# A change to a kernel

A Trainium2 kernel in raw Bass. Each change is traced through the code before it is run; then its result is given, and at the end why.

## The inputs

From the reference program:

~~~python
kernel_name = 'mk_conv_preact_d1_conv_nchw256_20b66c'
_drawn_inputs = setup_inputs
def setup_inputs(seed: int = 0):
    np.random.seed(seed)
    _w = jnp.asarray
    def _rec_inputs():
        import jax
        import jax.numpy as jnp
        _gk = jax.random.key(seed)
        x = -2.928e-05 + 0.1 * jax.random.normal(jax.random.fold_in(_gk, 1), (4, 256, 64, 64), jnp.float32)
        return x
    x = _rec_inputs()
    def _L0_conv_setup():
        import jax, jax.numpy as jnp
        import numpy as np
        B, C, H, W = (4, 256, 64, 64)
        CI = C // 2
        EPS = 1e-05
        key = jax.random.key(seed)
        ks = jax.random.split(key, 3)
        return {'x': jax.random.normal(ks[0], (B, C, H, W), dtype=jnp.float32) * 0.1, 'g_w': jax.random.normal(ks[1], (CI, C), dtype=jnp.float32) * 0.05, 'g_b': jnp.zeros((CI,), dtype=jnp.float32), 'W_w': jax.random.normal(ks[2], (C, CI), dtype=jnp.float32) * 0.05, 'W_b': jnp.zeros((C,), dtype=jnp.float32), 'gamma': jnp.ones((C,), dtype=jnp.float32), 'beta': jnp.zeros((C,), dtype=jnp.float32)}
    _L0_conv_all = _L0_conv_setup()
    _L0_conv_in = {k: v for k, v in _L0_conv_all.items() if k in ('g_w', 'g_b', 'W_w', 'W_b', 'gamma', 'beta', )}
    del _L0_conv_all
    return {
        "x": x,
        "L0_conv_g_w": _L0_conv_in["g_w"],
        "L0_conv_g_b": _L0_conv_in["g_b"],
        "L0_conv_W_w": _L0_conv_in["W_w"],
        "L0_conv_W_b": _L0_conv_in["W_b"],
        "L0_conv_gamma": _L0_conv_in["gamma"],
        "L0_conv_beta": _L0_conv_in["beta"],
    }
def setup_inputs(seed=0):
    import zlib
    import numpy as np
    out = dict(_drawn_inputs(seed))
    spreads = {'L0_conv_g_b': (0.0, 0.1),
     'L0_conv_W_b': (0.0, 0.1),
     'L0_conv_gamma': (1.0, 0.2),
     'L0_conv_beta': (0.0, 0.1)}
    factors = {}
    for name, (base, spread) in spreads.items():
        noise = np.random.default_rng([zlib.crc32(name.encode()), seed]).standard_normal(out[name].shape)
        drawn = base * np.exp(spread * noise) if base else spread * noise
        out[name] = jnp.asarray(drawn.astype(out[name].dtype))
    for name, factor in factors.items():
        out[name] = (out[name] * factor).astype(out[name].dtype)
    return out
~~~

## The kernel

This version passes the check below. Parts that the changes do not touch are left out, as marked.

~~~python
from contextlib import ExitStack
import concourse.bass as bass
from concourse import mybir
F32 = mybir.dt.float32
F32R = mybir.dt.float32r
ALU = mybir.AluOpType
ACT = mybir.ActivationFunctionType
AX = mybir.AxisListType
P = 128
B, C, N = 4, 256, 4096
CI = 128
K = C // P
W = 512
NB = N // W
T = W // P
TPB = NB * T
TILES = NB * TPB
GROUP = 8
GN_EPS, BN_EPS = 1e-5, 1e-5
SLOTS = 10
ROW_SLOT = 9
X_SLOT = 4
LBUFS = 1
HIS, LOS = 3, 2
# ... lines 25 to 42 left out
PRODUCT_NO = {jct: s for s, jct in enumerate(PRODUCTS)}
# ... lines 44 to 63 left out
LEFT = [p for p in range(TILES) if tile(p)[3]]
NLEFT = len(LEFT)
RIGHT = [p for p in range(TILES) if not tile(p)[3]]
LEFT_NO = {p: w for w, p in enumerate(LEFT)}
RIGHT_NO = {p: n for n, p in enumerate(RIGHT)}
LAST_LEFT = {max(p for p in LEFT if p // TPB == j): j for j in range(1, NB)}
LEFT_OF = {j: [w for w, p in enumerate(LEFT) if p // TPB == j] for j in range(1, NB)}
BEGIN_AT = {LEFT[LEFT_OF[j][0]] - 2: j for j in range(1, NB)}
assert all(s > LEFT[LEFT_OF[j - 1][-1]] for s, j in BEGIN_AT.items() if j > 1)
SELF = [p for p in LEFT if (tile(p)[0] in (2, 3, 4) and tile(p)[1] >= max(2, tile(p)[0] - 1)) or tile(p)[:2] == (5, 5)]
SELF_AT = {p: min(w for w, q in enumerate(LEFT) if q > p + 3) for p in SELF}
SPLIT = [p for p in range(TILES) if not tile(p)[3] or p in SELF]
SPLIT_NO = {p: n for n, p in enumerate(SPLIT)}
NSPLIT = len(SPLIT)
assert NSPLIT % LOS == 0
HI_BUF = [n % HIS for n in range(NSPLIT)]
HI_BEFORE = [max(q for q in range(n - 2 * HIS, n) if HI_BUF[q % NSPLIT] == HI_BUF[n]) for n in range(NSPLIT)]
# ... lines 81 to 84 left out
ADDS_AT = [[w for w in range(NLEFT) if add_step(w) == p] for p in range(TILES)]
def left_done(v):
    return LEFT[max(v, LEFT_OF[LEFT[v] // TPB][2])] + 1
IN_PSUM = [p for p in range(TILES) if not tile(p)[3]]
PSUM_NO = {p: n for n, p in enumerate(IN_PSUM)}
def last_use(u):
    j, c = CHUNKS[u]
    return j * TPB + ORDER[j].index((c, T - 1))
def plan_products():
    at = {}
    for j in range(1, NB):
# ... lines 96 to 98 left out
        more = [s for s in steps if tile(s)[3]]
        lack = n - len(where)
        if lack > 0:
            where = sorted(where + [more[q * len(more) // lack] if more else steps[-1] for q in range(lack)])
# ... lines 103 to 124 left out
ROWS_STEP = {j: max(MERGE_STEP[j] + 1, LEFT[LEFT_OF[j - 1][-1]] - 5 if j > 5 else 0) for j in range(1, NB)}
# ... lines 126 to 129 left out
def plan_exps():
    at = {}
    for j, c in CHUNKS:
        if turned_self(j, c):
            continue
        merged = MERGE_STEP[j] + 2 if j else FIRST_EXP
        for t in range(T):
            step = j * TPB + ORDER[j].index((c, 0)) - 7 + t
# ... lines 138 to 143 left out
assert all(s < j * TPB - LAG for j, s in MERGE_STEP.items())
EXPS_AT = {s: [x for x in PRODUCTS if EXP_STEP.get(x) == s] for s in range(FIRST_EXP, TILES)}
EXP_NO = {x: n for n, x in enumerate(x for s in range(FIRST_EXP, TILES) for x in EXPS_AT[s])}
# ... lines 147 to 149 left out
SPILLS = {k: [u for u, (j, c) in enumerate(CHUNKS) if c > j and SLOT[u] == k] for k in range(SLOTS)}
LAST_IN_SLOT = {k: max(u for u in range(len(CHUNKS)) if SLOT[u] == k) for k in range(SLOTS)}
assert LEFT_NO[last_use(LAST_IN_SLOT[X_SLOT])] >= LEFT_OF[NB - 4][2]
X_STEP = [last_use(LAST_IN_SLOT[X_SLOT + c // 2]) + 1 + c % 2 for c in range(NB)]
STATS_STEP = [X_STEP[c] + lag for c, lag in enumerate((6, 7, 9, 11, 6, 7, 5, 8))]
assert all(s >= X_STEP[c] + 5 for c, s in enumerate(STATS_STEP)) and STATS_STEP == sorted(STATS_STEP)
# ... lines 156 to 159 left out
XN_OF = {s: c for c, s in enumerate(XN_STEP)}
STATS_OF = {s: c for c, s in enumerate(STATS_STEP)}
NEXT_AT, NEXT_TO = XN_STEP[0] + 6, TILES - 18
NEXT_PRODUCTS = {NEXT_AT + q * (NEXT_TO - NEXT_AT) // (T * NB - 1): x for q, x in enumerate(PRODUCTS[:T * NB])}
assert XN_STEP[0] > max(PRODUCT_STEP.values()) + 1 and len(NEXT_PRODUCTS) == T * NB and len(STATS_OF) == NB
assert max(NEXT_PRODUCTS) + 1 < TILES + FIRST_EXP
INVERT_AT, TAKE_AT, SCALE_AT, WY_AT = 0, 1, 2, (5, 9)
# ... lines 167 to 171 left out
assert all(s > p for s, (c, h) in NEXT_G_AT.items() for p in range(TILES) if tile(p)[1] <= c)
# ... lines 173 to 178 left out
def plan_buffers():
# ... lines 180 to 182 left out
    buf, before, step = [], [], []
    for w, p in enumerate(LEFT):
        if turned_self(*tile(p)[:2]):
# ... lines 186 to 188 left out
            continue
# ... lines 190 to 192 left out
        opened = (tile(p)[1] * TPB + ORDER[tile(p)[1]].index((tile(p)[0], 0)) + 1) if k >= LBUFS and held[k] is None else 0
# ... lines 194 to 198 left out
LOADS = {k: [w for w in range(NLEFT) if LEFT_BUF[w] == k] for k in range(NBUFS)}
assert all(EXP_STEP[tile(LEFT[w])[1], tile(LEFT[w])[0], 0] < LEFT[LEFT_BEFORE[w]] - LAG
           for w in range(NLEFT) if LEFT_BEFORE[w] is not None)
SPARE_LAST = {c: max(w for w in range(NLEFT) if LEFT_BUF[w] is not None and LEFT_BUF[w] >= LBUFS
                     and SPARE_ROWS[LEFT_BUF[w] - LBUFS][1] == c) for c in NEXT_G}
SLOT_USE = [last_use(LAST_IN_SLOT[k]) for k in range(SLOTS)]
SPILLS_AT = {}
for _u, (_j, _c) in enumerate(CHUNKS):
    if _c > _j:
        SPILLS_AT.setdefault(TAKE_STEP.get((_j, _c, T - 1), -1), []).append(_u)
MAXROW_AT = {min(max(ROWS_STEP[j] + 2, LEFT[LEFT_OF[j - 1][-1]] - 1 if j > 1 else 0), LEFT[LEFT_OF[j][0]] - LAG - 1): j
             for j in range(1, NB)}
AHEAD = {s: min(w for w, p in enumerate(LEFT) if p > s + 6) for s in range(GROUP_AT + 2, max(NEXT_G_AT) + 1)}
FQ = 4
# ... lines 213 to 219 stand in the diff
def plan_final():
    at, free = {}, FIN_FROM
    step = (FIN_TO - FIN_FROM) / (3 * FQ)
    for n, piece in enumerate(FIN_ORDER):
        at[FIN_FROM + int(step * (n if n < 2 * FQ else 2 * FQ + (n - 2 * FQ) / 2))] = piece
    return at
FIN_AT |= plan_final()
G_HALF = (NB - 1) * TPB + ORDER[NB - 1].index((NB // 2 - 1, T - 1))
ROW_USED = {row: max(LEFT[w] for w in range(NLEFT) if LEFT_BUF[w] is not None and LEFT_BUF[w] >= LBUFS
                     and SPARE_ROWS[LEFT_BUF[w] - LBUFS] == row) for row in SPARE_ROWS}
LATE_FREE = {(False, 2, q): max(ROW_USED[0, 2 * q], ROW_USED[0, 2 * q + 1]) + 1 for q in range(FQ - 1)} | \
    {(True, 3, 0): max(ROW_USED[1, c] for c in range(2 * K)) + 1, (True, 3, 2): G_HALF + 1}
# ... lines 232 to 255 stand in the diff
        jj, i = divmod(s, TPB)
        body = s >= HEAD
        if body and 0 < jj < NB - 1 and i == TPB - 1:
            order.append((0, "sum", jj, 0))
        if not body and i == INVERT_AT:
            order.append((0, "sum", NB - 1, 0))
        if i == INVERT_AT + 1:
            order.append((0, "inv", jj - 1 if body else NB - 1, 0))
        if s in G_AT and (body or more):
            order.append((int(not body), "g", G_AT[s], 0))
        if more and s in NEXT_G_AT:
            order.append((1, "g", *NEXT_G_AT[s]))
        if i in WY_AT:
            order.append((0, "wy", jj - 1 if body else NB - 1, WY_AT.index(i)))
        if body and s in COLS_OF:
            order.append((0, "cols", COLS_OF[s], 0))
        if body and s in ROWS_OF:
            order.append((0, "rows", ROWS_OF[s], 0))
        if more and s in AVERAGE_AT:
            order.append((1, "gn", 0, AVERAGE_AT[s]))
    return order
SHARED = {more: plan_shared(more) for more in (False, True)}
# ... lines 278 to 281 left out
def nonlocal_block(nc, x, wg, bg, ww, vec, out):
    spill = nc.dram_tensor("spill", [PAIRS, P, T, W], F32, kind="Internal").ap()
# ... lines 284 to 286 left out
    with ExitStack() as ctx:
# ... lines 288 to 291 left out
        def sem(name):
            return ctx.enter_context(nc.semaphore(name))
        with ExitStack() as scope:
# ... lines 295 to 300 left out
            phi = scoped("phi", [P, HIS, W])
            plo = scoped("plo", [P, LOS, W])
# ... lines 303 to 305 left out
        fy_d = sb("fy_d", [P, N])
        keep = sb("keep", [P, HIS + LOS, W])
        ring = sb("ring", [P, SLOTS - 1, T, W])
        xs = ring[:, X_SLOT:X_SLOT + 4, :, :].rearrange("p s t w -> p (s t) w")
        def xraw(c):
# ... lines 311 to 316 stand in the diff
                    return fy_d[:, k * FW:(k + 1) * FW].rearrange("p (a w) -> p a w", w=W)
                if q == 1:
                    return ring[:, NB, FC * k:FC * (k + 1), :]
                at = K * FC * (q - 2) + FC * k
                return gf[:, at:at + FC, :, :].rearrange("p c t i -> p c (t i)")
            return (fx_a, fx_b)[b][:, k, q * FW:(q + 1) * FW].rearrange("p (a w) -> p a w", w=W)
        fy = [ring[:, 0:2, :, :].rearrange("p s t w -> p (s t w)"),
              ring[:, 2:4, :, :].rearrange("p s t w -> p (s t w)"),
              fy_c]
        wraw = ring[:, 0, 0, 0:K * CI].rearrange("p (k c) -> p k c", k=K)
        colmax = sb("colmax", [P, NB - 1, W])
        gf = sb("gf", [P, NB, T, CI])
        lbuf = sb("lbuf", [P, LBUFS, W])
        lsb = sb("lsb", [P, W])
        maxrow = sb("maxrow", [P, W])
        yn = sb("yn", [P, W])
# ... lines 333 to 355 left out
        bnp = sb("bnp", [P, 4, K])
        shift = sb("shift", [P, B, K])
        bank = psum("bank", [P, 8, W])
# ... lines 359 to 361 left out
        lacc = bank[:, 6, :]
        sps = bank[:, 7, :]
# ... lines 364 to 404 left out
        left_added = sem("left_added")
        tile_used = sem("tile_used")
# ... lines 407 to 417 left out
        wy_counted = sem("wy_counted")
        bn_own = sem("bn_own")
        bn_var = sem("bn_var")
        bn_rstd = sem("bn_rstd")
        bn_ready = sem("bn_ready")
        fin_x = [sem(f"fin_x{b}") for b in range(B - 1)]
# ... lines 424 to 429 stand in the diff
        bias_taken = sem("bias_taken")
        fin_scaled = sem("fin_scaled")
        fin_added = sem("fin_added")
        fin_out = sem("fin_out")
        block = ctx.enter_context(nc.Block())
        def spill_count(n, u):
            mine = SPILLS[SLOT[u]]
            per = 32 if SLOT[u] == ROW_SLOT else 16
            return n * (per * len(mine)) + per * (mine.index(u) + 1)
        def slot_tile(u, t):
            if SLOT[u] == ROW_SLOT:
                return (fy_c, fy_d)[t // 2][:, t % 2 * W:(t % 2 + 1) * W]
            return ring[:, SLOT[u], t, :]
        def left_at(w):
# ... lines 444 to 447 left out
            if k < LBUFS:
                return lbuf[:, k, :]
            h, row = SPARE_ROWS[k - LBUFS]
            return (fy_c, fy_d)[h][:, row * W:(row + 1) * W]
        def pool_subs(b, w):
# ... lines 453 to 462 stand in the diff
            b, q, k, h, n = UNITS[u]
            return fx(b, k, q)[:, h:h + n, :]
        def y_home(b, j):
            return colmax[:, j, :] if b == B - 1 and j < NB - 1 else yn[:, :]
# ... lines 467 to 469 left out
        def _(sp):
            def load_x(n, c):
                cols = slice(c * W, (c + 1) * W)
                sp.dma_start(xraw(c), xd[bass.ds(n, 1), :, :, cols].rearrange("b p k n -> p (b k) n")
                             ).then_inc(x_in[c], 16)
            def send(n, u):
                sp.wait_ge(f_taken, n * NPROD + PRODUCT_NO[(*CHUNKS[u], T - 1)] + 1)
                if SLOT[u] == ROW_SLOT:
                    for h, rows in enumerate((fy_c, fy_d)):
                        sp.dma_start(spill[pair(*CHUNKS[u]), :, 2 * h:2 * h + 2, :],
                                     rows[:, 0:2 * W].rearrange("p (t w) -> p t w", w=W)).then_inc(spilled[ROW_SLOT], 16)
                else:
                    sp.dma_start(spill[pair(*CHUNKS[u])], ring[:, SLOT[u], :, :]).then_inc(spilled[SLOT[u]], 16)
            def load_left(b, w):
                j, i, r, _ = tile(LEFT[w])
                v = LEFT_BEFORE[w]
                if v is not None:
                    sp.wait_ge(tile_used, b * TILES + left_done(v))
                elif LEFT_BUF[w] < LBUFS:
                    sp.wait_ge(spilled[SLOT[CHUNK_NO[i, j]]], spill_count(b, CHUNK_NO[i, j]))
                else:
                    sp.wait_ge(tile_used, b * TILES + LOAD_STEP[w])
                sp.dma_start(left_at(w), spill[pair(i, j), :, r, :]).then_inc(loaded[LEFT_BUF[w]], 16)
            def store_y(b, j):
                sp.wait_ge(y_made, b * NB + j + 1)
                sp.dma_start(yd[bass.ds(b, 1), :, j * W:(j + 1) * W].rearrange("b p w -> p (b w)"), yn[:, :]
                             ).then_inc(y_stored, 16)
            def load_final(is_x, b, q):
                cols = slice(q * FW, (q + 1) * FW)
                if is_x:
                    for k in range(K):
                        sp.dma_start(fx(b, k, q), xd[b, :, k, cols].rearrange("p (a w) -> p a w", w=W)
                                     ).then_inc(fin_x[b] if b < B - 1 else fin_x_last[q], 16)
                else:
                    sp.dma_start(fy[b][:, cols], yd[b, :, cols]).then_inc(fin_y[b], 16)
            def step(b, s, more, tail=False):
                for c in range(NB):
                    if more and X_STEP[c] == s:
                        sp.wait_ge(tile_used, b * TILES + s)
                        load_x(b + 1, c)
                for w in range(NLEFT):
# ... lines 511 to 514 left out
                if more and s - 1 in NEXT_PRODUCTS:
# ... lines 516 to 519 left out
                if more and j >= 1 and i == SCALE_AT + LATE[j - 1] + 1:
                    store_y(b, j - 1)
                if tail and s == SCALE_AT + LATE[NB - 1] + 1:
                    store_y(b - 1, NB - 1)
                if not more and s in FIN_AT:
# ... lines 525 to 531 stand in the diff
                            sp.wait_ge(left_added, b * NLEFT + LEFT_OF[NB - 4 if is_x else NB - 2][-1] + 1)
                        if is_x and n == 0:
                            sp.wait_ge(f_made, B * NPROD)
                        if not is_x and n == 0:
                            sp.wait_ge(y_stored, (B - 1) * (16 * NB))
# ... lines 537 to 539 left out
            sp.dma_start(wraw, wg.rearrange("(k p) c -> p k c", p=P)).then_inc(consts_in, 16)
            sp.dma_start(wwt[:, :], ww).then_inc(consts_in, 16)
            sp.dma_start(bgc[:, :], bg).then_inc(consts_in, 16)
            sp.dma_start(vecs[:, :, :], vec).then_inc(consts_in, 16)
# ... lines 544 to 548 left out
                for s in range(HEAD, TILES):
                    step(b, s, True)
                for s in range(HEAD):
                    step(b + 1, s, True, tail=True)
            for s in range(HEAD, TILES):
# ... lines 554 to 566 stand in the diff
        def _(pool):
            def rstd(n):
                pool.wait_ge(gn_var, n + 1)
                nc.gpsimd.tensor_tensor(gst[:, 3, :], gst[:, 2, :], neghalf[:, :], ALU.pow).then_inc(gn_rstd, 1)
            def make_xl(n, c):
                cols = slice(c * W, (c + 1) * W)
# ... lines 573 to 579 left out
            def make_self_lo(b, p):
                n = SPLIT_NO[p]
                pool.wait_ge(hi_made, b * NSPLIT + n + 1)
                pool.wait_ge(tile_used, b * TILES + split_tile(n - LOS) + 1)
                nc.gpsimd.tensor_tensor(plo[:, n % LOS, :], left_at(LEFT_NO[p]), phi[:, HI_BUF[n], :].bitcast(F32),
                                        ALU.subtract).then_inc(self_lo_made, 1)
            def image(b, more):
                for c in range(len(NEXT_G), NB):
                    make_gl(b, c)
                for w in range(NLEFT):
                    if more and w == AHEAD[GROUP_AT + 4]:
                        rstd(b + 1)
                    for c in range(NB):
                        if more and w == AHEAD[XN_STEP[c] + 1]:
                            make_xl(b + 1, c)
                    for s, (c, h) in NEXT_G_AT.items():
                        if more and h == 1 and w == AHEAD[s]:
# ... lines 597 to 600 left out
                    if not more and w in VSUBS:
                        continue
                    j = tile(LEFT[w])[0]
                    if w == LEFT_OF[j][0]:
                        pool.wait_ge(maxrow_made, b * (NB - 1) + j)
                    if LEFT_BUF[w] is not None:
                        mine = LOADS[LEFT_BUF[w]]
                        pool.wait_ge(loaded[LEFT_BUF[w]], b * (16 * len(mine)) + 16 * (mine.index(w) + 1))
                    nc.gpsimd.tensor_tensor(left_at(w), left_at(w), maxrow[:, :],
# ... lines 610 to 625 left out
                make_xl(0, c)
            for c in NEXT_G:
                make_gl(0, c)
            for b in range(B - 1):
                image(b, True)
# ... lines 631 to 636 stand in the diff
                act.wait_ge(gn_rstd, n + 1)
                for k in range(K):
                    nc.scalar.activation(gst[:, 4, k:k + 1], gst[:, 0, k:k + 1], ACT.Identity, scale=gst[:, 3, k:k + 1]
                                         ).then_inc(gn_bias, 1)
            def make_xn(n, c):
                act.wait_ge(gn_bias, n * K + K)
                for k in range(1 if (n, c) == (0, 0) else K):
                    last = nc.scalar.activation(xraw(c)[:, k, :], xraw(c)[:, k, :], ACT.Identity,
                                                scale=gst[:, 3, k:k + 1], bias=gst[:, 4, k:k + 1])
                last.then_inc(xn_made, 1)
            def make_xh(n, c, first=False):
                cols = slice(c * W, (c + 1) * W)
# ... lines 649 to 652 left out
                nc.scalar.copy(xh[:, mine, cols], xraw(c)[:, mine, :]).then_inc(xh_made, 1)
            def make_gh(b, c, first=False):
                if not first:
                    if c in SPARE_LAST:
                        used = max([p for p in range(TILES) if tile(p)[1] == c] + [LEFT[SPARE_LAST[c]]])
                        act.wait_ge(tile_used, (b - 1) * TILES + used + 1)
                        act.wait_ge(left_added, (b - 1) * NLEFT + SPARE_LAST[c] + 1)
                    elif c == len(NEXT_G):
                        act.wait_ge(tile_used, b * TILES)
                        act.wait_ge(left_added, b * NLEFT)
                act.wait_ge(g_added, b * (2 * NB) + 2 * c + 2)
                nc.scalar.copy(gh[:, c, :, :], gf[:, c, :, :]).then_inc(gh_made, 1)
            def exp_right(b, j, c, t):
                u = CHUNK_NO[j, c]
                if (c, t) == FIRST_OF[j]:
                    act.wait_ge(max_made, b * NB + j + 1)
                    nc.scalar.activation(nmax[:, j % 3, :], rmax[:, j % 3, :], ACT.Identity, scale=-1.0
# ... lines 670 to 677 left out
            def take_maxrow(b, j):
                act.wait_ge(rows_made, b * (NB - 1) + j)
                if j > 1:
                    act.wait_ge(left_sub, pool_subs(b, LEFT_OF[j][0]))
                if b == B - 1 and VSUBS[0] < LEFT_OF[j][0]:
                    act.wait_ge(left_sub_v, sum(v < LEFT_OF[j][0] for v in VSUBS))
                nc.scalar.copy(maxrow[:, :], sps).then_inc(maxrow_made, 1)
            def exp_left(b, p):
                w = LEFT_NO[p]
                if b == B - 1 and w in VSUBS:
                    act.wait_ge(left_sub_v, VSUBS.index(w) + 1)
# ... lines 689 to 691 left out
            def begin_left(b, j):
                w = LEFT_OF[j][0]
                act.wait_ge(left_exp, b * NLEFT + w + 1)
# ... lines 695 to 698 left out
                nc.scalar.copy(lacc, left_at(w)).then_inc(left_begun, 1)
            def split_hi(b, p, first=False):
                if tile(p)[3]:
                    act.wait_ge(left_exp, b * NLEFT + LEFT_NO[p] + 1)
                else:
                    act.wait_ge(turned, b * (TILES - NLEFT) + RIGHT_NO[p] + 1)
                n = SPLIT_NO[p]
                if HI_BEFORE[n] >= 0 or not first:
                    act.wait_ge(tile_used, b * TILES + split_tile(HI_BEFORE[n]) + 1)
                nc.scalar.copy(phi[:, HI_BUF[n], :], whole(p)).then_inc(hi_made, 1)
            def take_left(b, j):
                act.wait_ge(left_added, b * NLEFT + LEFT_OF[j][-1] + 1)
                nc.scalar.copy(lsb[:, :], lacc).then_inc(left_taken, 1)
            def take_inverse(b, j):
                act.wait_ge(inverse_spread, b * NB + j + 1)
                if j > 0:
                    if b == B - 1:
                        act.wait_ge(y_made, b * NB + j)
                    else:
# ... lines 718 to 727 stand in the diff
                if s in LAST_LEFT:
                    take_left(b, LAST_LEFT[s])
                if s in MAXROW_AT:
                    take_maxrow(b, MAXROW_AT[s])
                if s in BEGIN_AT:
# ... lines 733 to 737 left out
                elif more and s + LAG >= TILES:
# ... lines 739 to 741 left out
                if more and s - TILES in EXPS_AT:
# ... lines 743 to 746 left out
                if more and s - 1 in NEXT_G_AT and NEXT_G_AT[s - 1][1] == 1:
# ... lines 748 to 750 left out
                if more and s == GROUP_AT + 6:
                    make_bias(b + 1)
                if more and s in XN_OF:
                    make_xn(b + 1, XN_OF[s])
                if more and s - 1 in XN_OF:
                    make_xh(b + 1, XN_OF[s - 1])
            act.wait_ge(consts_in, 16 * 4)
            nc.scalar.copy(wgh[:, :, :], wraw).then_inc(wg_hi, 1)
# ... lines 759 to 772 left out
            for b in range(B - 1):
                for s in range(HEAD, TILES):
                    step(b, s, True)
                for s in range(HEAD):
                    step(b + 1, s, True, tail=True)
# ... lines 778 to 783 stand in the diff
                act.wait_ge(fin_wy, u + 1)
                for h in range(FW // W):
                    last = nc.scalar.copy(kept(u, h), unit_bank(u)[:, h, :])
                last.then_inc(fin_kept, 1)
            act.wait_ge(bn_ready, 1)
            for n_out, u in enumerate(EMIT):
                b, q, k, h, n = UNITS[u]
                if b == B - 1:
# ... lines 792 to 797 stand in the diff
        def _(dve):
            def count_x(n, c):
                dve.wait_ge(x_in[c], n * 16 + 16)
                for k in range(K):
                    last = nc.vector.bn_stats(bst[:, k, c, :], xraw(c)[:, k, :])
                last.then_inc(counted, 1)
            def group(n, stage):
# ... lines 805 to 810 left out
                elif stage == 1:
                    dve.wait_ge(gn_avg, n * 2 + 1)
                    part = sps[:, 4 * K:5 * K]
                    nc.vector.tensor_scalar(gst[:, 0, :], sps[:, 0:K], -1.0, None, ALU.mult)
                    nc.vector.tensor_tensor(part, sps[:, 0:K], mv[:, :, 0], ALU.subtract)
                    nc.vector.tensor_tensor(gst[:, 1, :], sps[:, 0:K], mv[:, :, 0], ALU.subtract).then_inc(gn_own, 1)
# ... lines 817 to 819 left out
                    nc.vector.tensor_tensor(gst[:, 1, :], part, mv[:, :, 1], ALU.add).then_inc(gn_in, 1)
                elif stage == 2:
                    dve.wait_ge(gn_avg, n * 2 + 2)
                    nc.vector.tensor_scalar(gst[:, 2, :], sps[:, K:2 * K], GN_EPS, None, ALU.add).then_inc(gn_var, 1)
                else:
                    dve.wait_ge(gn_bias, n * K + K)
                    for row, kept_row in ((4, 0), (3, 1)):
                        nc.vector.tensor_reduce(gnp[:, bass.ds(n, 1), kept_row, :].rearrange("p b k -> p (b k)"),
                                                gst[:, row, :].rearrange("p (k o) -> p k o", o=1), AX.X, ALU.add)
            def add_g(n, c, h, first=False):
                dve.wait_ge(g_made, n * (2 * NB) + 2 * c + h + 1)
                made = lacc if h == 1 and (first or c not in NEXT_G) else sps
                nc.vector.tensor_reduce(gf[:, c, 2 * h:2 * h + 2, :], made.rearrange("p (t o c) -> p t c o", t=T // 2, o=2),
                                        AX.X, ALU.add).then_inc(g_added, 1)
            def take_f(n, j, c, t, held=True):
                s = PRODUCT_NO[j, c, t]
                u = CHUNK_NO[j, c]
                if t == 0:
                    if SLOT[u] == ROW_SLOT:
                        dve.wait_ge(tile_used, n * TILES + max(p for p in RIGHT if p < TPB and tile(p)[1] < 2) + 1)
                    elif BEFORE[u] is not None:
                        dve.wait_ge(tile_used, n * TILES + last_use(BEFORE[u]) + 1)
                    else:
                        if held:
                            dve.wait_ge(tile_used, n * TILES + SLOT_USE[SLOT[u]] + 1 - TILES)
                        if 0 <= SLOT[u] - X_SLOT < 4:
                            dve.wait_ge(xl_made, n * NB + 2 * (SLOT[u] - X_SLOT) + 2)
# ... lines 847 to 850 left out
                if c > j and (j > 0 or t > 0):
                    cm = colmax[:, c - 1, :]
# ... lines 853 to 857 left out
            def merge_max(n, j):
# ... lines 859 to 862 left out
                else:
                    nc.vector.tensor_reduce(mx[:, :, 0], rowm[:, :, j:], AX.X, ALU.max)
                    dve.wait_ge(cols_made, n * (NB - 1) + j)
                    nc.vector.tensor_reduce(mx[:, :, 1], sps.rearrange("p (t c) -> p t c", t=T),
# ... lines 867 to 869 left out
            def split_lo(b, p, first=False):
                n = SPLIT_NO[p]
                dve.wait_ge(hi_made, b * NSPLIT + n + 1)
                if n >= LOS or not first:
                    dve.wait_ge(tile_used, b * TILES + split_tile(n - LOS) + 1)
                nc.vector.tensor_tensor(plo[:, n % LOS, :], whole(p), phi[:, HI_BUF[n], :].bitcast(F32),
                                        ALU.subtract).then_inc(lo_made, 1)
            def add_left(b, w):
                dve.wait_ge(left_exp, b * NLEFT + w + 1)
                of = LEFT_OF[LEFT[w] // TPB]
                if w == of[0]:
                    return
                if w == of[1]:
                    dve.wait_ge(left_begun, b * (NB - 1) + LEFT[w] // TPB)
                    nc.vector.tensor_tensor(lacc, left_at(w), lacc, ALU.add).then_inc(left_added, 2)
                else:
                    dve.wait_ge(left_added, b * NLEFT + w)
                    nc.vector.tensor_tensor(lacc, left_at(w), lacc, ALU.add).then_inc(left_added, 1)
            def subtract_row(b, w):
                mine = LOADS[LEFT_BUF[w]]
                dve.wait_ge(loaded[LEFT_BUF[w]], b * (16 * len(mine)) + 16 * (mine.index(w) + 1))
                dve.wait_ge(maxrow_made, b * (NB - 1) + tile(LEFT[w])[0])
                nc.vector.tensor_tensor(left_at(w), left_at(w), maxrow[:, :], ALU.subtract).then_inc(left_sub_v, 1)
            def sum_right(b, j):
                dve.wait_ge(right_exp, b * NEXP + LAST_EXP[j] + 1)
                first = j + 1 if turned_self(j, j) else j
                nc.vector.tensor_reduce(lpart[:, :, 1], rsum[:, j % 2, :, first:], AX.X, ALU.add).then_inc(right_summed, 1)
            def invert(b, j):
                dve.wait_ge(right_summed, b * NB + j + 1)
                if j > 0:
                    dve.wait_ge(left_summed, b * (NB - 1) + j)
                    nc.vector.tensor_reduce(lpart[:, :, 0], sps.rearrange("p (t m) -> p t m", t=T), AX.X, ALU.add
                                            ).then_inc(side_summed, 1)
                    dve.wait_ge(side_summed, b * (NB - 1) + j)
                    nc.vector.tensor_reduce(lsum[:, :], lpart[:, :, :], AX.X, ALU.add).then_inc(summed, 1)
                    dve.wait_ge(summed, b * (NB - 1) + j)
                nc.vector.reciprocal(linv[:, :], lsum[:, :] if j > 0 else lpart[:, :, 1]).then_inc(inverted, 1)
            def scale(b, j):
                dve.wait_ge(inverse_taken, b * NB + j + 1)
                nc.vector.tensor_tensor(y_home(b, j), yps[:, j % 2, :], yn[:, :], ALU.mult).then_inc(y_made, 1)
            def count_wy(b, j, h, wy=sps):
                dve.wait_ge(wy_made, b * (K * NB) + K * j + h + 1)
                nc.vector.bn_stats(bns[:, h, bass.ds(b * NB + j, 1), :].rearrange("p n s -> p (n s)"), wy
                                   ).then_inc(wy_counted, 1)
            def step(b, p, more, tail=False, first=False):
# ... lines 915 to 926 left out
                if more and p - 1 in NEXT_G_AT:
                    add_g(b + 1, *NEXT_G_AT[p - 1])
                if j >= 1 and i - 2 in WY_AT:
                    count_wy(b, j - 1, WY_AT.index(i - 2))
                if tail and i - 2 in WY_AT:
                    count_wy(b - 1, NB - 1, WY_AT.index(i - 2))
                if more and p in GROUP_STAGE:
# ... lines 934 to 938 left out
                if j >= 1 and i == SCALE_AT + LATE[j - 1]:
                    scale(b, j - 1)
                if tail and i == SCALE_AT + 1:
                    scale(b - 1, NB - 1)
                if more and p in STATS_OF:
                    count_x(b + 1, STATS_OF[p])
                if more and p - 1 in NEXT_PRODUCTS:
# ... lines 946 to 950 left out
                if not more and p + VSUB_LEAD in LEFT_NO and LEFT_NO[p + VSUB_LEAD] in VSUBS:
# ... lines 952 to 957 left out
            nc.vector.tensor_tensor(wbias[:, :], lacc[:, 0:2 * K].rearrange("p (k o) -> p k o", o=2)[:, :, 0],
                                    vecs[:, 0, :], ALU.add).then_inc(bias_taken, 1)
# ... lines 960 to 962 left out
            nc.vector.tensor_scalar(xraw(0)[:, 1, :], xraw(0)[:, 1, :], gst[:, 3, 1:2], gst[:, 4, 1:2], ALU.mult, ALU.add
                                    ).then_inc(head_xn, 1)
            dve.wait_ge(head_xn, 1)
            nc.vector.tensor_copy(xh[:, 1, 0:W], xraw(0)[:, 1, :]).then_inc(head_xh, 1)
            dve.wait_ge(head_xh, 1)
            nc.vector.tensor_tensor(xl[:, 1, 0:W], xraw(0)[:, 1, :], xh[:, 1, 0:W].bitcast(F32), ALU.subtract
# ... lines 969 to 986 left out
            nc.vector.tensor_scalar(gnp[:, :, 1, :], gnp[:, :, 1, :], 1.0, None, ALU.add)
            invert(B - 1, NB - 1)
            scale(B - 1, NB - 1)
            for k in range(K):
                count_wy(B - 1, NB - 1, k, wy=(sps, lacc)[k])
                dve.wait_ge(wy_counted, B * K * NB - K + k + 1)
# ... lines 993 to 995 left out
            nc.vector.tensor_scalar(bnp[:, 0, :], bnmv[:, :, 1], BN_EPS, None, ALU.add).then_inc(bn_var, 1)
            dve.wait_ge(bn_rstd, 1)
            nc.vector.tensor_tensor(bnp[:, 1, :], bnp[:, 0, :], vecs[:, 1, :], ALU.mult)
            nc.vector.tensor_tensor(bnp[:, 2, :], bnmv[:, :, 0], wbias[:, :], ALU.add).then_inc(bn_own, 1)
            dve.wait_ge(bn_own, 2)
            nc.vector.tensor_tensor(bnp[:, 2, :], bnp[:, 2, :], bnp[:, 1, :], ALU.mult)
            nc.vector.tensor_tensor(bnp[:, 3, :], wbias[:, :], bnp[:, 1, :], ALU.mult).then_inc(bn_own, 1)
            dve.wait_ge(bn_own, 3)
            nc.vector.tensor_tensor(bnp[:, 2, :], vecs[:, 2, :], bnp[:, 2, :], ALU.subtract).then_inc(bn_own, 1)
            dve.wait_ge(bn_own, 4)
            nc.vector.tensor_tensor(bnp[:, 3, :], bnp[:, 2, :], bnp[:, 3, :], ALU.add).then_inc(bn_own, 1)
            dve.wait_ge(bn_own, 5)
            for b in range(B):
                last = nc.vector.tensor_tensor(shift[:, b, :], bnp[:, 3, :], gnp[:, b, 0, :], ALU.add)
# ... lines 1010 to 1015 stand in the diff
                    dve.wait_ge(fin_kept, u + 1)
                    for a in range(n):
                        last = nc.vector.scalar_tensor_tensor(out=px[:, a, :], in0=kept(u, a), scalar=bnp[:, 1, k:k + 1],
                                                              in1=px[:, a, :], op0=ALU.mult, op1=ALU.add)
                else:
                    dve.wait_ge(fin_wy, u + 1)
                    last = nc.vector.scalar_tensor_tensor(out=px, in0=unit_bank(u), scalar=bnp[:, 1, k:k + 1], in1=px,
                                                          op0=ALU.mult, op1=ALU.add)
                last.then_inc(fin_added, 1)
        @block.tensor
        def _(pe):
            last_image = LastImage(B - 1)
            def average(n, stage, first=False):
# ... lines 1029 to 1031 left out
                nc.tensor.matmul(sps[:, K * stage:K * (stage + 1)], gavg[:, :], gst[:, 1, :] if stage else mv[:, :, 0],
                                 start=True, stop=True).then_inc(gn_avg, 1)
            def multiply(n, j, c, t, first=False):
# ... lines 1035 to 1039 left out
                rows = slice(j * W + t * P, j * W + (t + 1) * P)
                own = t * P if c == j else 0
                cols = slice(c * W + own, (c + 1) * W)
# ... lines 1043 to 1049 left out
                if own:
                    pe.wait_ge(f_taken, n * NPROD + s)
                    for above in range(t):
                        last = nc.tensor.transpose(fps[:, s % 2, above * P:(above + 1) * P],
                                                   ring[:, SLOT[CHUNK_NO[j, c]], above, own:own + P], ident[:, :])
                last.then_inc(f_made, 1)
            def make_g(b, c, h, first=False):
                if first:
                    if c > 0:
                        pe.wait_ge(g_added, 2 * c + h - 1)
                    elif h == 1:
                        pe.wait_ge(bias_taken, 1)
                elif h == 0 or c in NEXT_G:
                    shared_free(b, "g", c, h)
                elif c > len(NEXT_G):
# ... lines 1065 to 1067 left out
                made = lacc if h == 1 and (first or c not in NEXT_G) else sps
                for r in range(2 * h, 2 * h + 2):
                    rows = slice(c * W + r * P, c * W + (r + 1) * P)
# ... lines 1071 to 1090 left out
            def wait_left(b, p):
                w = LEFT_NO[p]
                if w in LEFT_OF[tile(p)[0]][:2]:
                    pe.wait_ge(left_exp, b * NLEFT + w + 1)
                else:
                    pe.wait_ge(left_added, b * NLEFT + w + 1)
            def attend(b, p, first=False):
# ... lines 1098 to 1109 left out
                if p not in SPLIT_NO:
                    nc.tensor.matmul(y, gf[:, c, r, :], left_at(LEFT_NO[p]), start=begin, stop=end).then_inc(tile_used, 1)
                    return
                n = SPLIT_NO[p]
                hi, lo = phi[:, HI_BUF[n], :], plo[:, n % LOS, :]
# ... lines 1115 to 1118 left out
                else:
                    pe.wait_ge(self_lo_made, b * len(SELF) + SELF.index(p) + 1)
                    wait_left(b, p)
                nc.tensor.matmul(y, gh[:, c, r, :], lo, start=False, stop=end).then_inc(tile_used, 1)
            def shared_free(n, kind, j, h=0):
                order = SHARED[not isinstance(n, LastImage)]
                at = next(q for q, use in enumerate(order) if use[1:] == (kind, j, h))
                image = n - order[at][0]
                ahead, kind, j, h = order[at - 1] if at else (0, "g", *LAST_HEAD_G)
# ... lines 1128 to 1130 left out
                elif kind == "sum":
                    pe.wait_ge(summed, n * (NB - 1) + j)
                elif kind == "inv":
                    pe.wait_ge(inverse_taken, n * NB + j + 1)
                elif kind == "cols":
                    pe.wait_ge(max_made, n * NB + j + 1)
                elif kind == "rows":
                    pe.wait_ge(maxrow_made, n * (NB - 1) + j)
                elif kind == "gn" and h == 0:
                    pe.wait_ge(gn_in, n * 2 + 2)
                elif kind == "gn":
# ... lines 1142 to 1147 stand in the diff
                for t in range(T):
                    last = nc.tensor.transpose(sps[:, t * P:(t + 1) * P], colmax[:, j - 1, t * P:(t + 1) * P],
                                               ident[:, :])
                last.then_inc(cols_made, 1)
            def spread_rows(b, j):
                shared_free(b, "rows", j)
                pe.wait_ge(max_made, b * NB + j + 1)
                for t in range(T):
                    last = nc.tensor.transpose(sps[:, t * P:(t + 1) * P], rmax[:, j % 3, t:t + 1].broadcast_to([P, P]),
                                               ident[:, :])
                last.then_inc(rows_made, 1)
            def sum_left(b, j):
                pe.wait_ge(left_taken, b * (NB - 1) + j)
                shared_free(b, "sum", j)
                for t in range(T):
                    last = nc.tensor.transpose(sps[:, t * P:(t + 1) * P], lsb[:, t * P:(t + 1) * P], ident[:, :])
                last.then_inc(left_summed, 1)
            def spread_inverse(b, j):
                pe.wait_ge(inverted, b * NB + j + 1)
                shared_free(b, "inv", j)
                for t in range(T):
                    last = nc.tensor.transpose(sps[:, t * P:(t + 1) * P], linv[:, t:t + 1].broadcast_to([P, P]),
                                               ident[:, :])
                last.then_inc(inverse_spread, 1)
            def project(b, j, h):
                pe.wait_ge(y_made, b * NB + j + 1)
                shared_free(b, "wy", j, h)
                nc.tensor.matmul(sps, wwt[:, h * P:(h + 1) * P], y_home(b, j), start=True, stop=True
                                 ).then_inc(wy_made, 1)
            def step(b, p, more, tail=False, first=False):
# ... lines 1178 to 1180 left out
                elif more:
# ... lines 1182 to 1184 left out
                if more and p in NEXT_PRODUCTS:
# ... lines 1186 to 1198 left out
                if more and p in NEXT_G_AT:
                    make_g(b + 1, *NEXT_G_AT[p])
                if j >= 1 and i in WY_AT:
                    project(b, j - 1, WY_AT.index(i))
                if tail and i in WY_AT:
                    project(b - 1, NB - 1, WY_AT.index(i))
# ... lines 1205 to 1208 left out
                if more and p in AVERAGE_AT:
# ... lines 1210 to 1214 left out
            for k in range(K):
                last = nc.tensor.matmul(lacc[:, 2 * k:2 * k + 2], wwt[:, k * P:(k + 1) * P], bgc[:, :],
# ... lines 1217 to 1235 left out
            def final_wy(u, parts):
                b, q, k, first, n = UNITS[u]
                for h in parts:
                    if h == 0:
                        if u == 0:
                            pe.wait_ge(f_taken, B * NPROD)
                        elif u == 1:
                            pe.wait_ge(lo_made, B * len(IN_PSUM))
                        elif u == 2:
# ... lines 1245 to 1254 stand in the diff
                    y = fy[b][:, at:at + W] if b < B - 1 else y_home(b, q * (FW // W) + first + h)
                    last = nc.tensor.matmul(unit_bank(u)[:, h, :], wwt[:, k * P:(k + 1) * P], y, start=True, stop=True)
                if parts[-1] == n - 1:
                    last.then_inc(fin_wy, 1)
            sum_left(last_image, NB - 1)
            final_wy(0, [0])
            spread_inverse(last_image, NB - 1)
            final_wy(0, [1])
            final_wy(1, [0])
            project(last_image, NB - 1, 0)
# ... lines 1265 to 1271 stand in the diff
    import numpy as np
    import concourse.bacc as bacc
    from concourse.bass_utils import run_bass_kernel_spmd
    nc = bacc.Bacc("TRN2", target_bir_lowering=False, num_devices=1, dynamic_dma_scratch_size=256)
    shape = np.shape(x)
# ... lines 1277 to 1289 left out
~~~

## The check

Each version is built for the chip and then run in the instruction-level simulator with its race detector on. The run must end, and the outputs must be finite and agree with the reference within bounds. A version can fail by a data race, a semaphore race, a deadlock, NaN or inf, wrong values, a read of memory that it has not written, or a refusal by the build. The simulator fills memory that was never written with NaN and refuses most reads of bytes that still belong to an earlier tile.

## Change 1, to the kernel above

~~~diff
--- before.py
+++ after.py
@@ -213,7 +213,7 @@
 FW = N // FQ
 FC = FW // W
 PIECES = [(b, q) for b in range(B) for q in range(FQ)]
-FIN_AT = {X_STEP[-1] + 2 + 3 * q: (True, 2, q) for q in range(FQ)}
+FIN_AT = {X_STEP[-1] + 2 + 3 * q: (True, 2, q) for q in range(1, FQ)}
 LAST_PRODUCT = max(PRODUCT_STEP.values())
 FIN_ORDER = [(True, q // FQ, q % FQ) for q in range(2 * FQ)] + [(False, q // FQ, q % FQ) for q in range(2 * FQ)]
 FIN_FROM, FIN_TO = LAST_PRODUCT + 6, TILES - 12
@@ -232,24 +232,34 @@
 LATE_AT = {}
 for _piece in sorted(LATE_FREE, key=lambda piece: LATE_FREE[piece]):
     LATE_AT[max(max(LATE_AT, default=0), LATE_FREE[_piece]) + 1] = _piece
-assert len(FIN_AT) == 5 * FQ and not set(FIN_AT) & set(LATE_AT) and max(LATE_AT) < TILES
+assert len(FIN_AT) == 5 * FQ - 1 and not set(FIN_AT) & set(LATE_AT) and max(LATE_AT) < TILES
 FIN_AT |= LATE_AT
 assert min(s for s, piece in FIN_AT.items() if piece[:2] == (False, 0)) > max(SLOT_USE[0], SLOT_USE[1]) + 1
 assert min(s for s, piece in FIN_AT.items() if piece[:2] == (False, 1)) > max(SLOT_USE[2], SLOT_USE[3]) + 1
 assert G_HALF + 1 < TILES
 VSUBS = [w for j, every in ((NB - 2, 3), (NB - 1, 4)) for w in [w for w in LEFT_OF[j] if LEFT_BUF[w] is not None][VSUB_FROM::every]]
-UNITS = [(b, q, k, 0, FW // W) for b, q in PIECES[:-1] for k in range(K)] + \
-    [(*PIECES[-1], k, h, 1) for k in range(K) for h in range(FW // W)]
-KEPT = 4
+HALF_PIECES = [(B - 1, 1), (B - 1, 3)]
+UNITS = [u for b, q in PIECES for u in ([(b, q, k, h, 1) for k in range(K) for h in range(FW // W)] if (b, q) in HALF_PIECES
+                                        else [(b, q, k, 0, FW // W) for k in range(K)])]
+KEPT = 2
+READY = [u for u, unit in enumerate(UNITS) if unit[:2] in ((B - 1, 2), (B - 1, 3))]
+READY_FROM = FC * 2
+MADE = len(UNITS) - len(READY)
+assert READY == list(range(MADE, len(UNITS)))
 def plan_emission():
-    rest = list(range(KEPT, len(UNITS)))
+    rest = list(range(KEPT, MADE))
     order, rest = rest[:4], rest[4:]
     for u in range(KEPT):
         order += [u] + rest[:3]
         rest = rest[3:]
+    for u in READY:
+        order += rest[:2] + [u]
+        rest = rest[2:]
     return order + rest
 EMIT = plan_emission()
 assert sorted(EMIT) == list(range(len(UNITS)))
+BY_DVE = [u for u in EMIT if u < MADE]
+BY_POOL = [u for u in EMIT if u >= MADE]
 def plan_shared(more):
     order = []
     for s in list(range(HEAD, TILES)) + list(range(HEAD)):
@@ -311,6 +321,8 @@
             return xs[:, K * c:K * (c + 1), :]
         def fx(b, k, q):
             if b == 2:
+                if q == 0:
+                    return keep[:, FC * k:FC * (k + 1), :]
                 return xs[:, K * FC * q + k:K * FC * (q + 1):K, :]
             if b == 3:
                 if q == 0:
@@ -424,6 +436,8 @@
         fin_x_last = [sem(f"fin_x_last{q}") for q in range(FQ)]
         fin_y = [sem(f"fin_y{b}") for b in range(B - 1)]
         fin_wy = sem("fin_wy")
+        wy_kept = sem("wy_kept")
+        fin_pool = sem("fin_pool")
         fin_kept = sem("fin_kept")
         left_sub_v = sem("left_sub_v")
         bias_made = sem("bias_made")
@@ -453,10 +467,14 @@
             n = b * NLEFT + w
             return n - sum(v < w for v in VSUBS) if b == B - 1 else n
         def kept(u, h):
-            n = FW // W * u + h
-            if n < HIS + LOS:
-                return keep[:, n, :]
-            return (lbuf[:, 0, :], maxrow[:, :], lsb[:, :])[n - HIS - LOS]
+            return (keep[:, HIS + LOS - 1, :], lbuf[:, 0, :], maxrow[:, :], lsb[:, :])[FW // W * u + h]
+        def wy_home(k, j, n=1):
+            if k == 0:
+                return ring[:, X_SLOT, j - READY_FROM:j - READY_FROM + n, :]
+            return colmax[:, j:j + n, :] if j < NB - 1 else yn[:, :].rearrange("p (a w) -> p a w", a=1)
+        def unit_ready(u):
+            b, q, k, h, n = UNITS[u]
+            return wy_home(k, q * FC + h, n)
         def unit_bank(u):
             return bank[:, 2 * (u % 4):2 * (u % 4) + UNITS[u][4], :]
         def unit_x(u):
@@ -525,7 +543,7 @@
                     is_x, n, q = FIN_AT[s]
                     if FIN_AT[s] in LATE_FREE:
                         sp.wait_ge(tile_used, b * TILES + LATE_FREE[FIN_AT[s]])
-                    elif q == 0:
+                    elif q == (1 if FIN_AT[s][:2] == (True, 2) else 0):
                         use = {(True, 2): SLOT_USE[4:8], (False, 0): SLOT_USE[0:2], (False, 1): SLOT_USE[2:4]}
                         if (is_x, n) in use:
                             sp.wait_ge(tile_used, b * TILES + max(use[is_x, n]) + 1)
@@ -554,13 +572,16 @@
                 step(B - 1, s, False)
             sp.wait_ge(tile_used, B * TILES)
             sp.wait_ge(left_added, B * NLEFT)
-            for piece in [(False, 2, q) for q in range(FQ)] + [(True, 3, q) for q in range(FQ)]:
+            for piece in [(False, 2, q) for q in range(FQ)] + [(True, 2, 0)] + [(True, 3, q) for q in range(FQ)]:
                 if piece not in LATE_FREE:
                     load_final(*piece)
             for n_out, u in enumerate(EMIT):
                 b, q, k, h, n = UNITS[u]
                 cols = slice(q * FW + h * W, q * FW + (h + n) * W)
-                sp.wait_ge(fin_added, n_out + 1)
+                if u < MADE:
+                    sp.wait_ge(fin_added, BY_DVE.index(u) + 1)
+                else:
+                    sp.wait_ge(fin_pool, BY_POOL.index(u) + 1)
                 sp.dma_start(outd[b, :, k, cols].rearrange("p (a w) -> p a w", w=W), unit_x(u)).then_inc(fin_out, 16)
             sp.wait_ge(fin_out, 16 * len(UNITS))
         @block.gpsimd
@@ -631,6 +652,9 @@
             image(B - 1, False)
             pool.wait_ge(bn_var, 1)
             nc.gpsimd.tensor_tensor(bnp[:, 0, :], bnp[:, 0, :], neghalf[:, :], ALU.pow).then_inc(bn_rstd, 1)
+            for u in BY_POOL:
+                pool.wait_ge(fin_scaled, EMIT.index(u) + 1)
+                nc.gpsimd.tensor_tensor(unit_x(u), unit_ready(u), unit_x(u), ALU.add).then_inc(fin_pool, 1)
         @block.scalar
         def _(act):
             def make_bias(n):
@@ -718,10 +742,18 @@
                         act.wait_ge(wy_made, b * (K * NB) + K * j)
                         act.wait_ge(y_stored, b * (16 * NB) + 16 * j)
                 nc.scalar.copy(yn[:, :], sps).then_inc(inverse_taken, 1)
+            def keep_wy(j, h, wy=sps):
+                act.wait_ge(wy_counted, (B - 1) * (K * NB) + K * j + h + 1)
+                if (j, h) == (READY_FROM, 0):
+                    act.wait_ge(tile_used, (B - 1) * TILES + SLOT_USE[X_SLOT] + 1)
+                    act.wait_ge(left_added, (B - 1) * NLEFT + LEFT_OF[NB - 4][-1] + 1)
+                nc.scalar.copy(wy_home(h, j)[:, 0, :], wy).then_inc(wy_kept, 1)
             def step(b, s, more, tail=False, first=False):
                 j, i = divmod(s, TPB)
                 if tail and s == TAKE_AT + 1:
                     take_inverse(b - 1, NB - 1)
+                if not more and j > READY_FROM and i - 3 in WY_AT:
+                    keep_wy(j - 1, WY_AT.index(i - 3))
                 if tail and s == HEAD - 1:
                     act.wait_ge(wy_made, b * (K * NB))
                     act.wait_ge(y_stored, b * (16 * NB))
@@ -778,6 +810,8 @@
             for s in range(HEAD, TILES):
                 step(B - 1, s, False)
             take_inverse(B - 1, NB - 1)
+            for h in range(K):
+                keep_wy(NB - 1, h, wy=(sps, lacc)[h])
             act.wait_ge(tile_used, B * TILES)
             act.wait_ge(left_added, B * NLEFT)
             for u in range(KEPT):
@@ -792,6 +826,8 @@
                     act.wait_ge(fin_x_last[q], 16 * K)
                 elif b not in [UNITS[v][0] for v in EMIT[:n_out]]:
                     act.wait_ge(fin_x[b], 16 * K * FQ)
+                if u >= MADE:
+                    nc.scalar.activation(unit_ready(u), unit_ready(u), ACT.Identity, scale=bnp[:, 1, k:k + 1])
                 nc.scalar.activation(unit_x(u), unit_x(u), ACT.Identity, scale=gnp[:, b, 1, k:k + 1],
                                      bias=shift[:, b, k:k + 1]).then_inc(fin_scaled, 1)
         @block.vector
@@ -1010,6 +1046,8 @@
             last.then_inc(bn_ready, 1)
             for n_out, u in enumerate(EMIT):
                 b, q, k, h, n = UNITS[u]
+                if u >= MADE:
+                    continue
                 dve.wait_ge(fin_scaled, n_out + 1)
                 px = unit_x(u)
                 if u < KEPT:
@@ -1142,6 +1180,8 @@
                     pe.wait_ge(gn_var, n + 1)
                 elif kind == "wy":
                     pe.wait_ge(wy_counted, n * (K * NB) + K * j + h + 1)
+                    if n == B - 1 and j >= READY_FROM:
+                        pe.wait_ge(wy_kept, K * (j - READY_FROM) + h + 1)
             def turn_cols(b, j):
                 shared_free(b, "cols", j)
                 pe.wait_ge(f_taken, b * NPROD + PRODUCT_NO[j - 1, j, T - 1] + 1)
@@ -1245,10 +1285,11 @@
                             pe.wait_ge(y_made, B * NB)
                         elif u == 3:
                             pe.wait_ge(wy_counted, B * K * NB)
+                            pe.wait_ge(wy_kept, K * (NB - READY_FROM))
                         elif u < 4 + KEPT:
                             pe.wait_ge(fin_kept, u - 3)
                         else:
-                            pe.wait_ge(fin_added, EMIT.index(u - 4) + 1)
+                            pe.wait_ge(fin_added, BY_DVE.index(u - 4) + 1)
                         if (q, k, first) == (0, 0, 0) and b < B - 1:
                             pe.wait_ge(fin_y[b], 16 * FQ)
                     at = q * FW + (first + h) * W
@@ -1265,7 +1306,7 @@
             pe.wait_ge(left_taken, B * (NB - 1))
             nc.tensor.matmul(lacc, wwt[:, P:2 * P], yn[:, :], start=True, stop=True).then_inc(wy_made, 1)
             final_wy(1, [1])
-            for u in range(2, len(UNITS)):
+            for u in range(2, MADE):
                 final_wy(u, range(UNITS[u][4]))
 _INS = ("x", "wg", "bg", "ww", "vec")
 def kernel(x, L0_conv_g_w, L0_conv_g_b, L0_conv_W_w, L0_conv_W_b, L0_conv_gamma, L0_conv_beta):
~~~

### Trace

**Step 1. The hunks in order.**
- `FIN_AT` drops piece (True,2,0), and the length assert becomes `5 * FQ - 1`.
- `UNITS` splits pieces (3,1) and (3,3) into halves. `KEPT` goes from 4 to 2. `READY`, `MADE`, `BY_DVE` and `BY_POOL` are new.
- `fx(2,k,0)` moves to `keep` rows 2k..2k+1.
- `wy_kept` and `fin_pool` are new semaphores.
- `kept` now uses `keep[4]`, `lbuf`, `maxrow`, `lsb`. `wy_home` uses ring slot 4, `colmax` and `yn`.
- SP: the guard moves to q == 1, a late load of (True,2,0) is added, and the output waits are split by maker.
- Pool: new adds for READY units.
- ACT: `keep_wy` copies PSUM to SBUF, and the final loop gains an in-place scaling.
- DVE skips READY units.
- PE: `shared_free` and `final_wy` gain `wy_kept` waits, and the loop stops at `MADE`.

**Step 2. Indices.** FW = 1024, FC = 2, READY_FROM = 4. Images 0 to 2 give units 0..23. Image 3 gives q0: 24, 25; q1: 26..29; q2: 30, 31; q3: 32..35. So READY = 30..35 and MADE = 30, and the assert holds.
Emission is 2,3,4,5,0,6,7,8,1,9,10,11,12,13,30,14,15,31,…,22,23,35,24..29. That is 36 distinct units.

**Step 3. Is `keep` free for fx(2,k,0)?** The load follows `sp.wait_ge(tile_used, B * TILES)`. Whatever `phi` and `plo` bytes lie under `keep` have had their last attend by then. Rows 0..3 take x and row 4 is `kept(0,0)`, so they are disjoint. `fin_x[2]` still receives 4·2·16 = 128, which is `16 * K * FQ`. Closed.

**Step 4. Is ring slot 4 free for `wy_home(0, j)`?** The piece that used rows 0..3 of `xs` is the one moved to `keep`. Pieces q = 1..3 use rows 4..15, which are slots 5..7. `keep_wy(4,0)` waits `SLOT_USE[X_SLOT] + 1` on `tile_used` and all of `LEFT_OF[4]` on `left_added`; later copies follow it on ACT. `SLOT_USE` is the last use of the slot's last chunk, so no later writer exists.

**Step 5. Does `keep_wy(j,1)` overwrite a y still needed?** It writes `colmax[:, j]` for j = 4..6, or `yn` for 7. It waits `wy_counted` = 48+2j+2, which follows the second projection, the last reader of y(3,j). Final units of image 3 that PE still makes read y 0..3 only. Closed.

**Step 6. Shared bank 7.** `keep_wy` waits DVE's count, so ACT and DVE do not read the bank together. The next PE user waits `K*(j-4)+h+1`: 1 for (4,0), 2 for (4,1), 6 for (6,1). ACT increments in that order. Bank 6 (`lacc`) and bank 7 are next rewritten by unit 3, which waits `wy_kept` 8. No collision remains.

**Step 7. Can this deadlock?** PE's project at i = 9 needs ACT's copy at i = 8, which needs DVE's count at i = 7, which needs PE at i = 5. `keep_wy` precedes `take_maxrow` inside the ACT step. The ACT look-ahead lines are partly left out, so this margin is not fully checkable, but the printed lines show no cycle.
Final loop: unit 4 waits `fin_kept` 1 and unit 6 waits `fin_added` 1 (unit 2). Unit 10 waits `BY_DVE.index(6)+1` = 6, and DVE reaches it with units 2,3,4,5,0,6, all made. Unit 29 waits on unit 25, but DVE emits 24 and 25 before 29. `BY_DVE.index(25)` precedes 29 in the list, so this runs.

**Step 8. Pool's operands.** Unit 30: ring[4, 0:2] is [P,2,512], and x from `gf` is [P,2,512]. Unit 31: `colmax[:, 4:6]`. Unit 35: `yn` viewed as [P,1,512]. All are in SBUF, which GpSimd may use. Pool waits `fin_scaled` at `EMIT.index(u)+1`, the second activation of the pair. The first is earlier on the same in-order queue, and the later increment covers it, as `make_xn` does with its `last`.

**Step 9. The new in-place read on ACT.** `nc.scalar.activation(unit_ready(u), unit_ready(u), ...)` reads bytes that ACT itself wrote in `keep_wy`. Which wait orders the two?
Before this read ACT waits on `tile_used`, `left_added`, `fin_wy` 1 and 2, `bn_ready`, `fin_x[b]` and `fin_x_last[q]`. It never waits on `wy_kept`.
For j = 4..6 PE has waited on `wy_kept` through `shared_free` (up to 6 if (6,1) precedes the next use), and ACT's `fin_wy` wait carries that back.
For j = 7 the only wait for counts 7 and 8 is in `final_wy` of unit 3, which shows as `fin_wy` 4. ACT waits only for `fin_wy` 2.
- `bn_ready` comes from DVE through `bn_rstd` and `wy_counted`, and the printed lines of that chain have no `wy_kept`.
- The `fin_x_last[3]` load was issued by SP after `tile_used` and `left_added` only.

So unit 33 (ring[4,3]) and unit 35 (`yn`) read an earlier ACT write that no semaphore orders.

**Step 10. Does queue order suffice?** The Trainium skill says ScalarE's queue is strict FIFO. Its VectorE page also warns that a same-engine read after write is not made safe by order: it names a ScalarE accumulator output read stale as the next op's `scale`, and says AWS's compiler treats such a pair as needing a semaphore. That page also says one intervening op removed the staleness on silicon, and here many activations intervene, so values would likely be right.
A race detector judges ordering, though. The kernel waits on its own engine's semaphores throughout: `make_xn` waits `gn_bias`, `begin_left` waits `left_exp`, and `invert` waits `right_summed`. Each of these is ACT reading ACT, or DVE reading DVE. The new read is the one without such a wait.

**Step 11. Weighing.** Placement, counts, banks, shapes and emission all close on printed lines. The remaining fault is the unordered read after write on ACT for chunk 7's kept projections, independent of schedule. The forecast is a data race report on ring slot 4, row 3, or on `yn`. Should the detector accept same-queue order, the version would pass.

Verdict before the run: it fails with a data race (chance of passing: 36 in 100).

### Result

The version failed with a data race.

~~~text
RaceCondition: Single-core race (core 0)
READ(ring) without proper synchronization with prior op WRITE(ring) which is Activation instruction #1891, but this READ is only synchronized with Activation instructions through #1890.
Prior Instruction I-7064 : ACT TensorCopy wait:S[wy_counted]>=63 out=[dt.float32@ring_set+9728:[[18432, 128], [1, 512]]] in=[dt.float32@bank_set+3584:[[4096, 128], [1, 512]]]  update:S[wy_kept]++1
Current Instruction I-7109 : ACT Activation wait:S[fin_x_last3]>=32 out=[dt.float32@ring_set+9728:[[18432, 128], [1, 512]]] in=[dt.float32@ring_set+9728:[[18432, 128], [1, 512]], 0, dt.float32@bnp_set+2:[[8, 128], [1, 1]], 0] func=ActivationFunctionType.Identity 
~~~

## Trying a fix

Step 9 found this. The prior TensorCopy, waiting `wy_counted` 63, is `keep_wy(7, 0)`; offset 9728 is ring slot 4, row 3. The reader is unit 33's added scaling, waiting `fin_x_last3` 32. Unit 35 shares the slip; a `wy_kept` wait before READY scalings supplies both orders.

~~~diff
--- before.py
+++ after.py
@@ -828,4 +828,5 @@
                     act.wait_ge(fin_x[b], 16 * K * FQ)
                 if u >= MADE:
+                    act.wait_ge(wy_kept, K * (NB - READY_FROM))
                     nc.scalar.activation(unit_ready(u), unit_ready(u), ACT.Identity, scale=bnp[:, 1, k:k + 1])
                 nc.scalar.activation(unit_x(u), unit_x(u), ACT.Identity, scale=gnp[:, b, 1, k:k + 1],
~~~

The copies for chunks 4 to 7 raise `wy_kept` by 1 each, two a chunk, so 8 is reached exactly and covers `ring` row 3 and `yn`. All eight are issued on ACT before the final loop and need nothing from it, so the wait cannot close a cycle. No increment or buffer changes. The remaining risk is a second fault hidden behind this one, in Pool's adds or the late loads, whose printed orders all appear to close. Chance of passing: 86 in 100.

The patched version passed the check.

The run confirms that the wait for 8 orders the reported pair and that no second fault in Pool's adds or the late loads was hidden; the patched version was not run on a chip. It cures the fault. The wait recurs for each of the six READY units, and once passed it holds for the rest. No part of the change is given up. Only units 33 and 35 need it, since only they read the copies of chunk 7.

## Why change 1 failed

The rule behind the message: a read on the engine that wrote the bytes still needs a semaphore path from that write or from a later compute instruction of the same queue, or an explicit drain between the two. Before the change ACT's final loop scaled only `unit_x(u)`, bytes loaded by DMA and covered by `fin_x` or `fin_x_last`. What ACT itself copied to `kept` was read by DVE, after `fin_kept`.

Chip: unclear. The skill's VectorE page measures stale same-engine reads, a ScalarE result among them, but only between consecutive instructions, and one intervening DVE op removed the staleness. Here many activations intervene, so stale data is unlikely but not guaranteed absent (not run).

The trace in hindsight. Step 9 decided it: it named the slot row, the missing `wy_kept` path and the contrast between `fin_wy` 2 and 4. Its conditional on (6,1) is no gap: the message has the read synchronized through #1890, the instruction just before `keep_wy(7, 0)`, so every earlier copy of `keep_wy` is covered. Units 30, 31 and 32 were read earlier on ACT without a report. Its claim on unit 35 and `yn` was not reached; the same wait covers it in the patched version.

The result settles step 10's doubt: queue order on ACT does not satisfy the detector. Step 8's reading holds as far as the check goes: the patched version passed with Pool still waiting only on the increment of the second activation.

Step 7 left part of ACT's look-ahead open because lines are left out. The passing run shows no deadlock.

To carry over. When a change makes an engine re-read SBUF that the same engine wrote, trace a semaphore path from that write, or from a later compute instruction of that engine's queue, to the read, or find an explicit drain between them, for the last trip of the loop too. A wait that only another engine performs counts only if its result comes back before the read.
